# Gated decay cross-attention with head normalisation and a block-quantised SiLU feed-forward

A Trainium2 kernel in raw Bass, and a series of changes to it. Each change is traced through the code, then its result is given.

After a setup phase for gates, transposed queries and quantised weights, the kernel works on 32 halves of four sequences each. Every engine runs the same 39 software-pipelined steps, in which each stage takes the half that lies its lag (`SUMS` to `LAST`) behind the step number: eight steps are unrolled, a `Fori` covers steps 8 to 31 (8 to 29 on the sync queue), and the remaining steps, unrolled again, drain the pipeline. The sync queue loads and stores, TensorE does the products and transposes into PSUM, ScalarE does `Exp`, `Tanh` and copies, VectorE does the normalisers, statistics and block scales, and Pool does the powers, the residual add and the subtraction that ends the rounding onto the grid. Some buffers are doubled by the parity `u.p`, while others such as `attw`, `xg` and `hg` are single. Cumulative semaphores, waited on with counts worked out from `Half.n` or `Half.k`, order producers and consumers.

## The inputs

The reference program's inputs, by name, type and shape:

~~~text
x: float32 [128, 64, 128]
ctx_1024: float32 [128, 64, 128]
L0_xattn_igate_kernel: float32 [384, 8]
L0_xattn_igate_bias: float32 [8]
L0_xattn_fgate_kernel: float32 [384, 8]
L0_xattn_fgate_bias: float32 [8]
L0_xattn_outnorm_weight: float32 [8, 16]
L0_ffn_w_gate: float32 [352, 128]
L0_ffn_w_up: float32 [352, 128]
L0_ffn_w_down: float32 [128, 352]
~~~

## The kernel

This version passes the check below. Parts that the changes do not touch are left out, as marked.

~~~python
from contextlib import ExitStack
import numpy as np
import concourse.bass as bass
from concourse import mybir
F32 = mybir.dt.float32
BF16 = mybir.dt.bfloat16
U16 = mybir.dt.uint16
ALU = mybir.AluOpType
ACT = mybir.ActivationFunctionType
AX = mybir.AxisListType
P = 128
B, S, E = 128, 64, 128
NH, DH = 8, 16
I = 352
IP = 384
BLK = 16
TOK = B * S
TILES = TOK // P
HB = 4
NHALF = B // HB
H4 = NH // 2
CH = 4
NCHUNK = TILES // CH
XB = E // BLK
IB = I // BLK
WB = 72
KD = 82
SUMS, HEADS, LN2, GATE, QUANT_H, DOWN, LAST = 1, 2, 3, 4, 5, 6, 7
LN_EPS = 1e-5
HEAD_EPS = 1e-6
NORM_EPS = 1e-6
MASKED = -1e30
EXP_MASK = 0x7F80
HALF_BIT = 0x0040
TO_ZERO = 1.0 - 2.0 ** -23
class Half:
    def __init__(self, k, p):
        self.k, self.p = k, p
    @property
    def n(self):
        return self.k * 2 + self.p
    def back(self, lag):
        q = self.p - lag
        return Half(self.k + q // 2, q % 2)
def wait(eng, sem, value):
    if isinstance(value, int) and value <= 0:
        return
    eng.wait_ge(sem, value)
def xattn_ffn(nc, x, ctxT, ig_kernel, ig_bias, fg_kernel, fg_bias, outnorm_w, w_gate, w_up, w_down, out):
    with ExitStack() as ctx:
        def sb(name, shape, dt=F32):
            return ctx.enter_context(nc.sbuf_tensor(name, shape, dt))
        def sem(name):
            return ctx.enter_context(nc.semaphore(name))
        gates_dram = nc.dram_tensor("gates_scratch", [2 * NH, TOK], F32, kind="Internal").ap()
        a_dram = nc.dram_tensor("a_scratch", [H4, 3, 16, 8, 2, S], BF16, kind="Internal").ap()
        m_dram = nc.dram_tensor("m_scratch", [2, 3, 16, 8, H4, S], BF16, kind="Internal").ap()
        x_all = sb("x_all", [P, TILES, E])
        qT_all = sb("qT_all", [P, TOK])
        em_all = sb("em_all", [P, TILES, NH])
        ident = sb("ident", [P, P])
# ... lines 62 to 75 left out
        D = [sb(f"D{t}", [P, 2, H4 * S]) for t in range(2)]
        C = [sb(f"C{p}", [P, 2, 2, H4 * S]) for p in range(2)]
        vbd = [sb(f"vbd{p}", [P, HB, NH, DH + 1]) for p in range(2)]
        sq = sb("sq", [P, 2, NH, DH])
        ss = sb("ss", [P, 2 * NH])
        nrm = sb("nrm", [P, 2, NH])
# ... lines 82 to 88 left out
        fac = sb("fac", [P, 2 * NH])
        att = sb("att", [P, 2, NH, DH])
        attw = sb("attw", [P, 2, E])
        stats = sb("stats", [P, CH, 6])
# ... lines 93 to 122 left out
        with ExitStack() as early:
            def esb(name, shape, dt=F32):
                return early.enter_context(nc.sbuf_tensor(name, shape, dt))
# ... lines 126 to 149 left out
        ps = [ctx.enter_context(nc.psum_tensor(f"ps{i}", [P, 512], F32)) for i in range(8)]
        LG = [ps[0], ps[1]]
        LD = ps[2]
        V = ps[3]
        DN = V[:, 0:2 * P]
        G = ps[4]
        GG, GU = ps[5], ps[6]
        TR = ps[7]
# ... lines 158 to 189 left out
        s_lg = sem("logits_ready")
        s_c = sem("c_done")
        s_v = sem("v_ready")
        s_vev = sem("v_copied")
        s_pv = sem("pv_done")
        s_sq = sem("squares_done")
        s_n = sem("normaliser_step")
        s_ss = sem("square_sums_done")
        s_head = sem("head_scale_step")
        s_att = sem("attention_scaled")
        s_attw = sem("attention_weighted")
        s_x1 = sem("x1_done")
        s_ln = sem("ln2_vector_step")
        s_lnp = sem("ln2_pool_step")
        s_xqv = sem("x_quant_vector_step")
        s_xg = sem("x_grid_done")
        s_xq = sem("xq_done")
        s_xtr = sem("xq_transposed")
        s_xev = sem("xqT_copied")
        s_gu = sem("gate_up_ready")
        s_th = sem("tanh_done")
        s_tg = sem("silu_done")
        s_h = sem("h_done")
        s_hqv = sem("h_quant_vector_step")
        s_hg = sem("h_grid_done")
        s_hq = sem("hq_done")
        s_htr = sem("hq_transposed")
        s_hev = sem("hqT_copied")
        s_dn = sem("down_ready")
        s_out = sem("out_made")
        s_st = [sem(f"out_stored{p}") for p in range(2)]
        LOADS = 4 + 8 + 2
        FILLS = 42
        NQV = 8
        def in_loop(eng, step):
            for s in range(8):
                step(Half(s // 2, s % 2), s)
            with eng.Fori(4, NHALF // 2) as i:
                step(Half(i, 0), None)
                step(Half(i, 1), None)
            for s in range(NHALF, NHALF + LAST):
                step(Half(s // 2, s % 2), s)
        def active(s, lag):
            return s is None or 0 <= s - lag < NHALF
        block = ctx.enter_context(nc.Block())
        @block.sync
        def _(sp):
            xt = x.rearrange("(t p) e -> p t e", p=P)
            for i in range(8):
                sp.dma_start(x_all[:, 8 * i:8 * i + 8, :], xt[:, 8 * i:8 * i + 8, :]).then_inc(s_x[i], 16)
                if i == 0:
                    for g, (kern, bias) in enumerate(((ig_kernel, ig_bias), (fg_kernel, fg_bias))):
                        sp.dma_start(gk[:, g], kern.rearrange("(c p) h -> p c h", p=P)).then_inc(s_gk, 16)
                    sp.wait_ge(s_wzero, 2)
                    for g, (kern, bias) in enumerate(((ig_kernel, ig_bias), (fg_kernel, fg_bias))):
                        for j in range(4):
                            r = 32 * j + NH * g
                            sp.dma_start(gate_bias[r:r + NH, :],
                                         bias.rearrange("(h o) -> h o", o=1)).then_inc(s_gk, 16)
                    sp.dma_start(wn_row[:, :], outnorm_w.rearrange("h d -> (h d)").partition_broadcast(P)
                                 ).then_inc(s_gk, 16)
            for g, w in enumerate((w_gate, w_up)):
                for c in range(3):
                    n = min(P, I - c * P)
                    at = (3 * g + c) * XB
                    sp.dma_start(wall[0:n, at:at + XB, :],
                                 w[c * P:c * P + n, :].rearrange("n (b d) -> n b d", d=BLK)).then_inc(s_w, 16)
            sp.dma_start(wall[:, 6 * XB:6 * XB + IB, :],
                         w_down.rearrange("n (b d) -> n b d", d=BLK)).then_inc(s_w, 16)
            def store_gates(r):
                sp.wait_ge(s_gev, r + 1)
                for j in range(4):
                    cols = bass.ds(r * (4 * CH * P) + j * CH * P, CH * P)
                    sp.dma_start(gates_dram[:, cols], g_row[32 * j:32 * j + 2 * NH, :]).then_inc(s_gst, 16)
            with sp.Fori(0, NCHUNK // 4) as r:
                store_gates(r)
            sp.wait_ge(s_gst, NCHUNK * 16)
            rows = gates_dram.rearrange("g (b c) -> (g b) c", b=16)
            sp.dma_start(gi[:].rearrange("p a s -> p (a s)"), rows[0:P, :]).then_inc(s_gld, 16)
            sp.dma_start(gf[:].rearrange("p a s -> p (a s)"), rows[P:2 * P, :]).then_inc(s_gld, 16)
            for which in range(2):
                sp.wait_ge(s_parts, which + 1)
                for hd in range(NH):
                    src = parts[which][16 * hd:16 * hd + 16]
                    for part in range(3):
                        if which == 0:
                            dst = a_dram[hd // 2, part, :, :, hd % 2, :]
                        else:
                            dst = m_dram[hd % 2, part, :, :, hd // 2, :]
                        sp.dma_start(dst, src[:, part]).then_inc(s_am, 16)
            sp.wait_ge(s_am, 48 * 16)
            for j in range(4):
                sp.wait_ge(s_qst[j], NCHUNK // 4 * 16)
            sp.wait_ge(s_fill, FILLS)
            kT_v = ctxT.rearrange("e (n b s) -> e n b s", b=HB, s=S)
            q_v = qT_all[:].rearrange("e (n b s) -> e n b s", b=HB, s=S)
            a_v = a_dram.rearrange("a p x y t s -> (a p) (x y t s)")
            m_v = m_dram.rearrange("t p x y a s -> (t p) (x y a s)")
            out_v = out.rearrange("(t p) e -> p t e", p=P)
            def load(u):
                wait(sp, s_v, u.n - 1)
                for j in range(4):
                    for h2 in range(2):
                        r = 32 * j + 16 * h2
                        sp.dma_start(kTm[u.p][r:r + 16, :, h2, :],
                                     kT_v[r:r + 16, bass.ds(u.n, 1)].rearrange("e o b s -> e (o b) s")
                                     ).then_inc(s_ld[u.p], 16)
                    r = 32 * j
                    sp.dma_start(qbd[u.p][r:r + 32, :, j, :],
                                 q_v[r:r + 32, bass.ds(u.n, 1)].rearrange("e o b s -> e (o b) s")
                                 ).then_inc(s_ld[u.p], 16)
                sp.dma_start(dl[u.p][64:76].rearrange("r b c -> r (b c)"),
                             a_v[:, bass.ds(u.n * (HB * 2 * S), HB * 2 * S)]).then_inc(s_ld[u.p], 16)
                sp.dma_start(dr[u.p][76:82].rearrange("r b c -> r (b c)"),
                             m_v[:, bass.ds(u.n * (HB * H4 * S), HB * H4 * S)]).then_inc(s_ld[u.p], 16)
            def store(u):
                sp.wait_ge(s_out, u.n + 1)
                sp.dma_start(out_v[:, bass.ds(u.n * 2, 2), :], out_sb[u.p][:]).then_inc(s_st[u.p], 16)
            load(Half(0, 0))
            def step(u, s):
                if active(s, -1):
                    load(u.back(-1))
                if active(s, LAST):
                    store(u.back(LAST))
            for s in range(8):
                step(Half(s // 2, s % 2), s)
            with sp.Fori(4, NHALF // 2 - 1) as i:
                step(Half(i, 0), None)
                step(Half(i, 1), None)
            for s in range(NHALF - 2, NHALF + LAST):
                step(Half(s // 2, s % 2), s)
            for p in range(2):
                sp.wait_ge(s_st[p], 16 * (NHALF // 2))
        @block.gpsimd
        def _(pool):
            g = nc.gpsimd
            g.memset(wall[:], 0.0).then_inc(s_wzero, 1)
            g.memset(gate_bias[:], 0.0).then_inc(s_wzero, 1)
            g.memset(wq_gate[:], 0.0).then_inc(s_fill, 1)
            g.memset(wkv_gate[:], 0.0).then_inc(s_fill, 1)
            g.memset(neg_half[:], -0.5).then_inc(s_fill, 1)
            g.memset(ln_eps[:], LN_EPS).then_inc(s_fill, 1)
            g.memset(head_eps[:], HEAD_EPS).then_inc(s_fill, 1)
            g.memset(ident[:], 0.0).then_inc(s_fill, 1)
            g.memset(center[:], 1.0 / DH).then_inc(s_fill, 1)
            pool.wait_ge(s_fill, 7)
            g.affine_select(out=ident[:], in_=ident[:], compare_op=ALU.not_equal, fill=1.0, base=0,
                            pattern=[[-1, P]], channel_multiplier=1).then_inc(s_const, 1)
            cv = center[:].rearrange("p (h d) -> p h d", d=DH)
            g.affine_select(out=cv, in_=cv, compare_op=ALU.is_ge, fill=0.0, base=0,
                            pattern=[[-DH, NH], [0, DH]], channel_multiplier=1).then_inc(s_fill, 1)
            pool.wait_ge(s_fill, 8)
            g.affine_select(out=cv, in_=cv, compare_op=ALU.is_ge, fill=0.0, base=DH - 1,
                            pattern=[[DH, NH], [0, DH]], channel_multiplier=-1).then_inc(s_fill, 1)
            pool.wait_ge(s_fill, 9)
            pool.wait_ge(s_const, 1)
            g.tensor_tensor(center[:], ident[:], center[:], ALU.subtract).then_inc(s_fill, 1)
            g.memset(keep[:], 1.0).then_inc(s_fill, 1)
            g.memset(drop[:], 0.0).then_inc(s_fill, 1)
# ... lines 349 to 352 left out
            def fill(ins):
                nonlocal filled
                ins.then_inc(s_fill, 1)
                filled += 1
                pool.wait_ge(s_fill, filled)
# ... lines 358 to 372 left out
                top = dr[p][0:64].rearrange("r b (a s) -> r (b a) s", s=S)
                low = dr[p][64:96].rearrange("r b (a s) -> r b a s", s=S)
                fill(g.memset(dr[p][0:64], 0.0))
                fill(g.memset(dr[p][64:96], 1.0))
                fill(g.affine_select(out=top, in_=top, compare_op=ALU.is_ge, fill=MASKED, base=0,
                                     pattern=[[0, HB * H4], [1, S]], channel_multiplier=-1))
                fill(g.affine_select(out=low, in_=low, compare_op=ALU.is_ge, fill=0.0, base=0,
                                     pattern=[[0, HB], [-3, H4], [0, S]], channel_multiplier=1))
                fill(g.affine_select(out=low, in_=low, compare_op=ALU.is_ge, fill=0.0, base=2,
                                     pattern=[[0, HB], [3, H4], [0, S]], channel_multiplier=-1))
            def chunk_rstd(c):
                pool.wait_ge(s_mv, (c + 1) * CH)
                g.tensor_tensor(var_x[:], mv[:, :, 1], ln_eps[:, 0:CH], ALU.add).then_inc(s_vx, 1)
                pool.wait_ge(s_vx, c + 1)
                g.tensor_tensor(rstd_x[:], var_x[:], neg_half[:, 0:CH], ALU.pow).then_inc(s_rstd, 1)
            with pool.Fori(0, NCHUNK) as c:
                chunk_rstd(c)
            def head_scale(u):
                pool.wait_ge(s_n, 4 * u.n + 4)
                g.tensor_tensor(rn2[:], rn[:], rn[:], ALU.mult).then_inc(s_head, 1)
                pool.wait_ge(s_ss, u.n + 1)
                pool.wait_ge(s_head, 5 * u.n + 1)
                g.tensor_tensor(var_s[:], ss[:], rn2[:], ALU.mult).then_inc(s_head, 1)
                pool.wait_ge(s_head, 5 * u.n + 2)
                g.tensor_tensor(var_e[:], var_s[:], head_eps[:], ALU.add).then_inc(s_head, 1)
                pool.wait_ge(s_head, 5 * u.n + 3)
                g.tensor_tensor(rstd_h[:], var_e[:], neg_half[:, 0:16], ALU.pow).then_inc(s_head, 1)
                pool.wait_ge(s_head, 5 * u.n + 4)
                wait(pool, s_att, u.n)
                g.tensor_tensor(fac[:], rstd_h[:], rn[:], ALU.mult).then_inc(s_head, 1)
            def residual(u):
                pool.wait_ge(s_att, u.n + 1)
                wait(pool, s_x1, u.n)
                g.tensor_tensor(attw[:], att[:].rearrange("p t h d -> p t (h d)"),
                                wn_row[:].unsqueeze(1).broadcast_to([P, 2, E]), ALU.mult).then_inc(s_attw, 1)
                pool.wait_ge(s_attw, u.n + 1)
                xa = x_all[:, bass.ds(u.n * 2, 2), :]
                g.tensor_tensor(xa, xa, attw[:], ALU.add).then_inc(s_x1, 1)
            def ln2_rstd(u):
                pool.wait_ge(s_ln, 6 * u.n + 4)
                g.tensor_tensor(var_x[:, 0:2], mv[:, 0:2, 1], ln_eps[:, 0:2], ALU.add).then_inc(s_lnp, 1)
                pool.wait_ge(s_lnp, 2 * u.n + 1)
                g.tensor_tensor(rstd_x[:, 0:2], var_x[:, 0:2], neg_half[:, 0:2], ALU.pow).then_inc(s_lnp, 1)
            def x_grid(u):
                pool.wait_ge(s_xqv, NQV * u.n + NQV)
                wait(pool, s_xq, u.n)
                g.tensor_tensor(xg[:], xs[u.p][:], xw[u.p][:], ALU.subtract).then_inc(s_xg, 1)
                pool.wait_ge(s_xg, u.n + 1)
                wait(pool, s_xtr, u.n - 1)
                g.tensor_tensor(xq[u.p][:].rearrange("p t (b d) -> p (t b) d", d=BLK), xg[:],
                                xscale[u.p][:].unsqueeze(2).broadcast_to([P, 2 * XB, BLK]),
                                ALU.mult).then_inc(s_xq, 1)
            def h_grid(u):
                pool.wait_ge(s_hqv, NQV * u.n + NQV)
                wait(pool, s_hq, 2 * u.n)
                g.tensor_tensor(hg[:], hs[u.p][:], hw[u.p][:], ALU.subtract).then_inc(s_hg, 1)
                pool.wait_ge(s_hg, u.n + 1)
                wait(pool, s_htr, 2 * u.n - 2)
                for t in range(2):
                    g.tensor_tensor(hq[u.p][:, t, 0:I].rearrange("p (b d) -> p b d", d=BLK),
                                    hg[:, t * IB:(t + 1) * IB, :],
                                    hscale[u.p][:, t * IB:(t + 1) * IB].unsqueeze(2).broadcast_to([P, IB, BLK]),
                                    ALU.mult).then_inc(s_hq, 1)
            def step(u, s):
                if active(s, HEADS):
                    head_scale(u.back(HEADS))
                if active(s, LN2):
                    ln2_rstd(u.back(LN2))
                if active(s, HEADS):
                    residual(u.back(HEADS))
                if active(s, QUANT_H):
                    h_grid(u.back(QUANT_H))
                if active(s, LN2):
                    x_grid(u.back(LN2))
            in_loop(pool, step)
        @block.scalar
        def _(act):
            a = nc.scalar
            def copy_qT(r, j):
                c = r * 4 + j
                act.wait_ge(s_qtr, c + 1)
                wait(act, s_gp, r)
                wait(act, s_qst[j], r * 16)
                a.activation(qT_c[j][:], ps[j % 2][:], ACT.Copy).then_inc(s_qev, 1)
                act.wait_ge(s_qev, c + 1)
                act.dma_start(qT_all[:, bass.ds(c * (CH * P), CH * P)], qT_c[j][:]).then_inc(s_qst[j], 16)
            def copy_gates(r):
                act.wait_ge(s_gp, r + 1)
                wait(act, s_gst, r * 64)
                a.activation(g_row[:], ps[2][:], ACT.Identity, bias=gate_bias[:]).then_inc(s_gev, 1)
# ... lines 463 to 465 left out
            def gates_round(r, more):
                for j in range(4):
                    copy_qT(r, j)
                copy_gates(r)
                if more:
                    for j in range(4):
                        cols = bass.ds(r * (4 * CH * P) + (4 + j) * CH * P, CH * P)
                        act.dma_start(ctxT_c[j][:], ctxT[:, cols]).then_inc(s_ctxc[j], 16)
            gates_round(0, True)
            with act.Fori(1, NCHUNK // 4 - 1) as r:
                gates_round(r, True)
            gates_round(NCHUNK // 4 - 1, False)
# ... lines 478 to 493 left out
            def exp_d(u, t):
                act.wait_ge(s_logd, 2 * u.n + t + 1)
                wait(act, s_c, 2 * u.n + t - 1)
                a.activation(D[t][:].rearrange("p b c -> p (b c)"), LD[:], ACT.Exp).then_inc(s_exp, 1)
            def copy_v(u):
                act.wait_ge(s_v, u.n + 1)
                wait(act, s_pv, 2 * u.n - 2)
                a.activation(vbd[u.p][:].rearrange("p b h d -> p (b h) d")[:, :, 0:DH],
                             V[:].rearrange("p (g d) -> p g d", d=DH), ACT.Copy).then_inc(s_vev, 1)
            def squares(u):
                act.wait_ge(s_pv, 2 * u.n + 2)
                wait(act, s_ss, u.n)
                gv = G[:, 0:272].rearrange("p (g d) -> p g d", d=DH + 1)[:, :, 0:DH]
                a.activation(sq[:].rearrange("p t h d -> p (t h) d"), gv, ACT.Square,
                             scale=0.25).then_inc(s_sq, 1)
            def copy_xqT(u):
                act.wait_ge(s_xtr, u.n + 1)
                wait(act, s_gu, 2 * u.n)
                a.activation(xqT[:].rearrange("p t n -> p (t n)"), TR[:, 0:2 * P], ACT.Copy).then_inc(s_xev, 1)
            def tanh_gate(u, t):
                act.wait_ge(s_gu, 2 * u.n + t + 1)
                wait(act, s_tg, 2 * u.n + t - 1)
                a.activation(th[t][:], GG[:, 0:I], ACT.Tanh, scale=0.5).then_inc(s_th, 1)
            def copy_hqT(u, t):
                act.wait_ge(s_htr, 2 * u.n + t + 1)
                wait(act, s_dn, u.n)
                a.activation(hqT[t][:].rearrange("p c n -> p (c n)"), TR[:, 0:IP], ACT.Copy).then_inc(s_hev, 1)
            def step(u, s):
                if active(s, HEADS):
                    squares(u.back(HEADS))
                if active(s, 0):
                    exp_d(u, 0)
                if active(s, DOWN):
                    copy_hqT(u.back(DOWN), 0)
                if active(s, GATE):
                    copy_xqT(u.back(GATE))
                if active(s, 0):
                    exp_d(u, 1)
                if active(s, DOWN):
                    copy_hqT(u.back(DOWN), 1)
                if active(s, GATE):
                    tanh_gate(u.back(GATE), 0)
                if active(s, 0):
                    copy_v(u)
                if active(s, GATE):
                    tanh_gate(u.back(GATE), 1)
            in_loop(act, step)
        @block.vector
        def _(dve):
# ... lines 543 to 549 left out
            def norm_chunk(c, j2):
# ... lines 551 to 560 left out
                for t in range(CH):
                    v.tensor_scalar(q_tok[j2][:, t, :],
                                    x_all[:, bass.ds(c * CH + t, 1), :].rearrange("p o e -> p (o e)"),
                                    mv[:, t, 0:1], rstd_x[:, t:t + 1], ALU.subtract, ALU.mult).then_inc(s_q, 1)
            for i in range(8):
                dve.wait_ge(s_x[i], 16)
# ... lines 567 to 571 left out
            def link(ins):
                nonlocal k
                k += 1
                ins.then_inc(s_wchain, 1)
                dve.wait_ge(s_wchain, k)
            link(v.tensor_reduce(wmax[:], wall[:], AX.X, ALU.max, apply_absolute_value=True))
            link(v.tensor_scalar(wscale[:], wmax[:], 1.0 / 6.0, 1e-12, ALU.mult, ALU.max))
            link(v.reciprocal(winv[:], wscale[:]))
            link(v.tensor_scalar(wmax[:], winv[:], TO_ZERO, None, ALU.mult))
            link(v.tensor_tensor(wy[:], wall[:], wmax[:].unsqueeze(2).broadcast_to(wb), ALU.mult))
            wtop = wy[:].rearrange("p b d -> p (b d)").bitcast(U16)[:, 1:2 * WB * BLK:2]
            link(v.tensor_scalar(wv[:].rearrange("p b d -> p (b d)").bitcast(U16), wtop, EXP_MASK, HALF_BIT,
                                 ALU.bitwise_and, ALU.bitwise_or))
            link(v.tensor_scalar(ww[:], wv[:], 1.5, 2.0 ** 22, ALU.max, ALU.mult))
            link(v.tensor_tensor(wall[:], wy[:], ww[:], ALU.add))
            link(v.tensor_tensor(wy[:], wall[:], ww[:], ALU.subtract))
            link(v.tensor_tensor(wall[:], wy[:], wscale[:].unsqueeze(2).broadcast_to(wb), ALU.mult))
            dve.wait_ge(s_ga, 3)
            v.scalar_tensor_tensor(out=lf[:], in0=gf[:], scalar=0.0, in1=gt[:], op0=ALU.min,
# ... lines 591 to 594 left out
            v.tensor_tensor_scan(cs[:].rearrange(flat), keep[:].rearrange(flat), lf[:].rearrange(flat), 0.0,
                                 ALU.mult, ALU.add).then_inc(s_gd, 1)
            dve.wait_ge(s_gd, 2)
            v.tensor_tensor(av[:], gi[:], cs[:], ALU.subtract).then_inc(s_gd, 1)
            dve.wait_ge(s_gd, 3)
            v.tensor_tensor_scan(mx[:].rearrange(flat), drop[:].rearrange(flat), av[:].rearrange(flat), 0.0,
                                 ALU.add, ALU.max).then_inc(s_gd, 1)
            dve.wait_ge(s_gd, 4)
            v.tensor_tensor(res[:], cs[:], mx[:], ALU.add).then_inc(s_gd, 1)
            n = 5
            for which, src in ((0, av), (1, mx)):
                pt = parts[which]
                if which == 1:
                    v.tensor_scalar(lf[:], mx[:], -1.0, None, ALU.mult).then_inc(s_gd, 1)
                    n += 1
                    dve.wait_ge(s_gd, n)
                    src = lf
                v.tensor_copy(pt[:, 0], src[:]).then_inc(s_gd, 1)
                dve.wait_ge(s_gd, n + 1)
                v.tensor_tensor(cs[:], src[:], pt[:, 0], ALU.subtract).then_inc(s_gd, 1)
                dve.wait_ge(s_gd, n + 2)
                v.tensor_copy(pt[:, 1], cs[:]).then_inc(s_gd, 1)
                dve.wait_ge(s_gd, n + 3)
                v.tensor_tensor(gi[:], cs[:], pt[:, 1], ALU.subtract).then_inc(s_gd, 1)
                dve.wait_ge(s_gd, n + 4)
                v.tensor_copy(pt[:, 2], gi[:]).then_inc(s_parts, 1)
                n += 4
            dve.wait_ge(s_emev, 4)
            def c_product(u, t):
                dve.wait_ge(s_exp, 2 * u.n + t + 1)
                dve.wait_ge(s_lg, 2 * u.n + t + 1)
                wait(dve, s_pv, 2 * u.n + t - 3)
                v.scalar_tensor_tensor(out=C[u.p][:, t].rearrange("p b c -> p (b c)"), in0=LG[t][:],
                                       scalar=DH ** -0.5, in1=D[t][:].rearrange("p b c -> p (b c)"),
                                       op0=ALU.mult, op1=ALU.mult).then_inc(s_c, 1)
            def normaliser(u):
                dve.wait_ge(s_sq, u.n + 1)
                nv = G[:, 0:272].rearrange("p (t h d) -> p t h d", h=NH, d=DH + 1)[:, :, :, DH]
                v.scalar_tensor_tensor(out=nrm[:], in0=nv, scalar=-1.0, in1=em_all[:, bass.ds(u.n * 2, 2), :],
                                       op0=ALU.mult, op1=ALU.max).then_inc(s_n, 1)
                dve.wait_ge(s_n, 4 * u.n + 1)
                v.tensor_tensor(nrm2[:], nv, nrm[:], ALU.max).then_inc(s_n, 1)
                dve.wait_ge(s_n, 4 * u.n + 2)
                v.tensor_scalar(nrm_e[:], nrm2[:].rearrange("p t h -> p (t h)"), NORM_EPS, None,
                                ALU.add).then_inc(s_n, 1)
                dve.wait_ge(s_n, 4 * u.n + 3)
                wait(dve, s_head, 5 * u.n)
                v.reciprocal(rn[:], nrm_e[:]).then_inc(s_n, 1)
            def square_sums(u):
                v.tensor_reduce(ss[:], sq[:].rearrange("p t h d -> p (t h) d"), AX.X, ALU.add).then_inc(s_ss, 1)
            def scale_heads(u):
                dve.wait_ge(s_head, 5 * u.n + 5)
                wait(dve, s_attw, u.n)
                gv = G[:, 0:272].rearrange("p (g d) -> p g d", d=DH + 1)[:, :, 0:DH]
                v.tensor_tensor(att[:].rearrange("p t h d -> p (t h) d"), gv,
                                fac[:].unsqueeze(2).broadcast_to([P, 2 * NH, DH]), ALU.mult).then_inc(s_att, 1)
            def ln2_stats(u):
                dve.wait_ge(s_x1, u.n + 1)
                for t in range(2):
                    v.bn_stats(stats[:, t, :], x_all[:, bass.ds(u.n * 2 + t, 1), :].rearrange("p o e -> p (o e)")
                               ).then_inc(s_ln, 1)
            def ln2_aggregate(u):
                for t in range(2):
                    v.bn_aggr(mv[:, t, :], stats[:, t, :]).then_inc(s_ln, 1)
            def ln2_apply(u):
                dve.wait_ge(s_lnp, 2 * u.n + 2)
                for t in range(2):
                    v.tensor_scalar(xn[:, t, :],
                                    x_all[:, bass.ds(u.n * 2 + t, 1), :].rearrange("p o e -> p (o e)"),
                                    mv[:, t, 0:1], rstd_x[:, t:t + 1], ALU.subtract, ALU.mult).then_inc(s_ln, 1)
            def quantise(u, sm, src, mxv, scale, inv, inv_z, y, vv, w, s_, blocks, free_sem):
                at = NQV * u.n
                v.tensor_reduce(mxv[:], src, AX.X, ALU.max, apply_absolute_value=True).then_inc(sm, 1)
                dve.wait_ge(sm, at + 1)
                wait(dve, free_sem[0], free_sem[1])
                v.tensor_scalar(scale[:], mxv[:], 1.0 / 6.0, 1e-12, ALU.mult, ALU.max).then_inc(sm, 1)
                dve.wait_ge(sm, at + 2)
                v.reciprocal(inv[:], scale[:]).then_inc(sm, 1)
                dve.wait_ge(sm, at + 3)
                v.tensor_scalar(inv_z[:], inv[:], TO_ZERO, None, ALU.mult).then_inc(sm, 1)
                dve.wait_ge(sm, at + 4)
                v.tensor_tensor(y[:], src, inv_z[:].unsqueeze(2).broadcast_to([P, blocks, BLK]),
                                ALU.mult).then_inc(sm, 1)
                dve.wait_ge(sm, at + 5)
                top = y[:].rearrange("p b d -> p (b d)").bitcast(U16)[:, 1:2 * blocks * BLK:2]
# ... lines 680 to 682 left out
                v.tensor_scalar(w[:].rearrange("p b d -> p (b d)"), vv[:], 1.5, 2.0 ** 22, ALU.max,
                                ALU.mult).then_inc(sm, 1)
            def x_quant(u):
                dve.wait_ge(s_ln, 6 * u.n + 6)
                quantise(u, s_xqv, xn[:].rearrange("p t (b d) -> p (t b) d", d=BLK), xmax, xscale[u.p], xinv,
                         xinv_z, xy, xv, xw[u.p], xs[u.p], 2 * XB, (s_xq, u.n - 1))
                dve.wait_ge(s_xqv, NQV * u.n + 7)
                v.tensor_tensor(xs[u.p][:], xy[:], xw[u.p][:], ALU.add).then_inc(s_xqv, 1)
            def h_quant(u):
                dve.wait_ge(s_h, 2 * u.n + 2)
                quantise(u, s_hqv, h[u.p][:].rearrange("p t (b d) -> p (t b) d", d=BLK), hmax, hscale[u.p], hinv,
                         hinv_z, hy, hv, hw[u.p], hs[u.p], 2 * IB, (s_hq, 2 * u.n - 2))
                dve.wait_ge(s_hqv, NQV * u.n + 7)
                v.tensor_tensor(hs[u.p][:], hy[:], hw[u.p][:], ALU.add).then_inc(s_hqv, 1)
            def silu_mul(u, t):
                dve.wait_ge(s_th, 2 * u.n + t + 1)
                v.scalar_tensor_tensor(out=tg[t][:], in0=th[t][:], scalar=1.0, in1=GG[:, 0:I],
                                       op0=ALU.add, op1=ALU.mult).then_inc(s_tg, 1)
                dve.wait_ge(s_tg, 2 * u.n + t + 1)
                wait(dve, s_hqv, NQV * (u.n - 1) if not isinstance(u.n, int) else max(0, NQV * (u.n - 1)))
                v.scalar_tensor_tensor(out=h[u.p][:, t, :], in0=tg[t][:], scalar=0.5, in1=GU[:, 0:I],
                                       op0=ALU.mult, op1=ALU.mult).then_inc(s_h, 1)
            def final_add(u):
                dve.wait_ge(s_dn, u.n + 1)
                wait(dve, s_st[u.p], 16 * u.k)
                v.tensor_tensor(out_sb[u.p][:], x_all[:, bass.ds(u.n * 2, 2), :],
                                DN.rearrange("p (t e) -> p t e", e=E), ALU.add).then_inc(s_out, 1)
            def step(u, s):
                if active(s, LN2):
                    ln2_stats(u.back(LN2))
                if active(s, LAST):
                    final_add(u.back(LAST))
                if active(s, LN2):
                    dve.wait_ge(s_ln, 6 * u.back(LN2).n + 2)
                if active(s, HEADS):
                    normaliser(u.back(HEADS))
                    square_sums(u.back(HEADS))
                if active(s, LN2):
                    ln2_aggregate(u.back(LN2))
                if active(s, 0):
                    c_product(u, 0)
                if active(s, HEADS):
                    scale_heads(u.back(HEADS))
                if active(s, LN2):
                    ln2_apply(u.back(LN2))
                if active(s, QUANT_H):
                    h_quant(u.back(QUANT_H))
                if active(s, 0):
                    c_product(u, 1)
                if active(s, LN2):
                    x_quant(u.back(LN2))
                if active(s, GATE):
                    silu_mul(u.back(GATE), 0)
                    silu_mul(u.back(GATE), 1)
            in_loop(dve, step)
        @block.tensor
        def _(pe):
# ... lines 740 to 760 left out
            gates_round(0)
            with pe.Fori(1, NCHUNK // 4) as r:
                gates_round(r)
            pe.wait_ge(s_wchain, 10)
# ... lines 765 to 778 left out
            def logits(u, t):
# ... lines 780 to 785 left out
                mm.then_inc(s_logd, 1)
                wait(pe, s_c, 2 * u.n + t - 1)
                for b in range(2):
                    mm = te.matmul(LG[t][:, b * 256:(b + 1) * 256],
                                   kTm[u.p][:, 2 * t + b].rearrange("p h s -> p (h s)"),
                                   qbd[u.p][:, 2 * t + b].rearrange("p h s -> p (h s)"), start=True, stop=True)
                mm.then_inc(s_lg, 1)
            def centred_v(u):
                wait(pe, s_vev, u.n)
                if not isinstance(u.n, int) or u.n > LAST - 1:
                    pe.wait_ge(s_out, u.n - (LAST - 1))
                for tb in range(HB):
                    mm = te.matmul(V[:, tb * P:(tb + 1) * P], kTm[u.p][:, tb].rearrange("p h s -> p (h s)"),
                                   center[:], start=True, stop=True)
                mm.then_inc(s_v, 1)
            def sums(u, t):
                pe.wait_ge(s_c, 2 * u.n + t + 1)
                if t == 0:
                    pe.wait_ge(s_vev, u.n + 1)
                    wait(pe, s_att, u.n)
                for a4 in range(H4):
                    for b in range(2):
                        at = t * 136 + a4 * 34
                        mm = te.matmul(G[64 * b:64 * b + 64, at:at + 34], C[u.p][:, t, b, a4 * S:(a4 + 1) * S],
                                       vbd[u.p][:, 2 * t + b, 2 * a4:2 * a4 + 2, :].rearrange("p h d -> p (h d)"),
                                       start=True, stop=True)
                mm.then_inc(s_pv, 1)
            def x_turn(u, s):
                pe.wait_ge(s_xq, u.n + 1)
                if active(s, DOWN):
                    pe.wait_ge(s_hev, 2 * (u.n - (DOWN - GATE)) + 1)
                wait(pe, s_xev, u.n)
                for t in range(2):
                    tr = te.transpose(TR[:, t * P:(t + 1) * P], xq[u.p][:, t, :], ident[:])
                tr.then_inc(s_xtr, 1)
            def gate_up(u, t):
                pe.wait_ge(s_xev, u.n + 1)
                wait(pe, s_h, 2 * u.n + t)
                te.matmul(GG[:, 0:I], xqT[:, t, :], wT[:, 0, 0:I], start=True, stop=True)
                te.matmul(GU[:, 0:I], xqT[:, t, :], wT[:, 1, 0:I], start=True, stop=True).then_inc(s_gu, 1)
            def h_turn(u, t, s):
                pe.wait_ge(s_hq, 2 * u.n + t + 1)
                wait(pe, s_hev, 2 * u.n + t)
                x_before = t if active(s, GATE) else 1
                last_x = u.n + (DOWN - GATE) - 1 + x_before
                wait(pe, s_xev, min(last_x + 1, NHALF) if isinstance(last_x, int) else last_x + 1)
                for c in range(3):
                    tr = te.transpose(TR[:, c * P:(c + 1) * P], hq[u.p][:, t, c * P:(c + 1) * P], ident[:])
                tr.then_inc(s_htr, 1)
            def down(u):
                pe.wait_ge(s_hev, 2 * u.n + 2)
                v_before = u.n + DOWN + 1
                pe.wait_ge(s_vev, min(v_before, NHALF) if isinstance(v_before, int) else v_before)
                wait(pe, s_out, u.n)
                for t in range(2):
                    for c in range(3):
                        mm = te.matmul(DN[:, t * P:(t + 1) * P], hqT[t][:, c, :], wdT[:, c, :],
                                       start=(c == 0), stop=(c == 2))
                mm.then_inc(s_dn, 1)
            def step(u, s):
                if active(s, 0):
                    logits(u, 0)
                if active(s, DOWN):
                    h_turn(u.back(DOWN), 0, s)
                if active(s, 0):
                    logits(u, 1)
                if active(s, GATE):
                    x_turn(u.back(GATE), s)
                if active(s, DOWN):
                    h_turn(u.back(DOWN), 1, s)
                if active(s, 0):
                    centred_v(u)
                if active(s, GATE):
                    gate_up(u.back(GATE), 0)
                if active(s, SUMS):
                    sums(u.back(SUMS), 0)
                    sums(u.back(SUMS), 1)
                if active(s, GATE):
                    gate_up(u.back(GATE), 1)
                if active(s, DOWN):
                    down(u.back(DOWN))
            in_loop(pe, step)
def kernel(x, ctx_1024, L0_xattn_igate_kernel, L0_xattn_igate_bias, L0_xattn_fgate_kernel,
           L0_xattn_fgate_bias, L0_xattn_outnorm_weight, L0_ffn_w_gate, L0_ffn_w_up, L0_ffn_w_down):
    import concourse.bacc as bacc
    from concourse.bass_utils import run_bass_kernel_spmd
    arrays = {
# ... lines 873 to 884 left out
    args = [nc.dram_tensor(n, a.shape, mybir.dt.from_np(a.dtype), kind="ExternalInput").ap()
            for n, a in arrays.items()]
    out = nc.dram_tensor("out", (TOK, E), F32, kind="ExternalOutput").ap()
# ... lines 888 to 891 left out
~~~

## The check

Each version is built for the chip and then run in the instruction-level simulator with its race detector on. The run must end, and the outputs must be finite and agree with the reference within bounds. A version can fail by a data race (a PSUM bank conflict among them), a semaphore race, a deadlock, NaN or inf, wrong values, a read of memory that it has not written, or a refusal by the build. The simulator fills memory that was never written with NaN and refuses most reads of bytes that still belong to an earlier tile.

## Change 1, to the kernel above

~~~diff
--- before.py
+++ after.py
@@ -26,6 +26,7 @@
 WB = 72
 KD = 82
 SUMS, HEADS, LN2, GATE, QUANT_H, DOWN, LAST = 1, 2, 3, 4, 5, 6, 7
+PEEL = 10
 LN_EPS = 1e-5
 HEAD_EPS = 1e-6
 NORM_EPS = 1e-6
@@ -222,9 +223,9 @@
         FILLS = 42
         NQV = 8
         def in_loop(eng, step):
-            for s in range(8):
+            for s in range(PEEL):
                 step(Half(s // 2, s % 2), s)
-            with eng.Fori(4, NHALF // 2) as i:
+            with eng.Fori(PEEL // 2, NHALF // 2) as i:
                 step(Half(i, 0), None)
                 step(Half(i, 1), None)
             for s in range(NHALF, NHALF + LAST):
@@ -311,9 +312,9 @@
                     load(u.back(-1))
                 if active(s, LAST):
                     store(u.back(LAST))
-            for s in range(8):
+            for s in range(PEEL):
                 step(Half(s // 2, s % 2), s)
-            with sp.Fori(4, NHALF // 2 - 1) as i:
+            with sp.Fori(PEEL // 2, NHALF // 2 - 1) as i:
                 step(Half(i, 0), None)
                 step(Half(i, 1), None)
             for s in range(NHALF - 2, NHALF + LAST):
~~~

The change introduces `PEEL = 10` and uses it so that every engine unrolls ten steps in Python and starts its `Fori` at 5 instead of 4. Two things are to be checked: whether every engine, the sync queue included, runs each step exactly once, and whether steps 8 and 9, now with integer `Half.n`, take the same `active` branches and wait counts as the loop body.

`in_loop` runs `range(PEEL)`, steps 0 to 9. `eng.Fori(PEEL // 2, NHALF // 2)` has `i` from 5 to 15 with two steps a trip, steps 10 to 31, and `range(NHALF, NHALF + LAST)` gives 32 to 38. The sync queue runs 0 to 9, then `i` from 5 to 14, steps 10 to 29, then 30 to 38. Both lists hold 39 steps with no gap and no repeat. Step 10 is `Half(5, 0)`, so the parity `u.p` still alternates.

For `s` of 8 and 9, `s - lag` over lags -1 to 7 lies between 1 and 10, inside 0 to 31. Every `active` is true, as it is for `None`. `centred_v` has `u.n` of 8 and 9, above `LAST - 1`, and waits for 2 and 3 on `s_out`, which is `u.n - (LAST - 1)`. In `h_turn` and `down` the `min` with 32 does not bite. In `silu_mul` the `max` returns 24 and 32. `final_add` at step 8 has `u.k` of 0, and the skipped wait would have asked for 0. The counts are the loop's own.

Verdict: it passes the check.

Result: the version passed the check.

## Change 2, to the kernel above

~~~diff
--- before.py
+++ after.py
@@ -402,7 +402,6 @@
                 g.tensor_tensor(fac[:], rstd_h[:], rn[:], ALU.mult).then_inc(s_head, 1)
             def residual(u):
                 pool.wait_ge(s_att, u.n + 1)
-                wait(pool, s_x1, u.n)
                 g.tensor_tensor(attw[:], att[:].rearrange("p t h d -> p t (h d)"),
                                 wn_row[:].unsqueeze(1).broadcast_to([P, 2, E]), ALU.mult).then_inc(s_attw, 1)
                 pool.wait_ge(s_attw, u.n + 1)
~~~

The change removes from `residual` the wait on `s_x1` that stood before the multiply writing `attw`. Two things are to be checked: whether the previous half's add into `x_all` has finished reading `attw` before that multiply overwrites it, and whether the `s_ln` wait in `ln2_rstd` precedes `residual` with a sufficient count in the first steps, the `Fori` and the last steps.

`residual` for half n runs in step n+2, and the add that reads `attw` for half n-1 was issued in step n+1. In Pool's `step`, `ln2_rstd(u.back(LN2))` stands before `residual(u.back(HEADS))`, so half n-1 passes `pool.wait_ge(s_ln, 6 * u.n + 4)` first. Earlier halves supply 6(n-1) increments. The next four come from the `bn_stats` and `bn_aggr` pairs of half n-1, which VectorE issues after `dve.wait_ge(s_x1, u.n + 1)`, a count of n. The n-th increment of `s_x1` is the completion of that add, so `attw` has been read before the multiply starts.

In step 2 `residual` takes half 0, which has no earlier reader, and `ln2_rstd` is not active. In step 3 `ln2_rstd` waits for 4 ahead of half 1. In the `Fori` both calls are always active, one half apart. In step 33 `ln2_rstd` takes half 30 and waits for 184 ahead of `residual` for half 31, the last one. The sufficient count stands ahead of every overwrite.

Verdict: it passes the check.

Result: the version passed the check.

## Change 3, to the kernel above

~~~diff
--- before.py
+++ after.py
@@ -415,7 +415,6 @@
                 g.tensor_tensor(rstd_x[:, 0:2], var_x[:, 0:2], neg_half[:, 0:2], ALU.pow).then_inc(s_lnp, 1)
             def x_grid(u):
                 pool.wait_ge(s_xqv, NQV * u.n + NQV)
-                wait(pool, s_xq, u.n)
                 g.tensor_tensor(xg[:], xs[u.p][:], xw[u.p][:], ALU.subtract).then_inc(s_xg, 1)
                 pool.wait_ge(s_xg, u.n + 1)
                 wait(pool, s_xtr, u.n - 1)
~~~

The change removes from `x_grid` the wait on `s_xq` that stood before the subtraction writing `xg`. Two things are to be checked: whether the previous half's multiply into `xq` has finished reading the single buffer `xg` before the subtraction overwrites it, and whether that order also holds in the last steps, where `exp_d` and `c_product` no longer run.

`x_grid` for half n runs in step n+3, and the multiply that reads `xg` for half n-1 was issued on Pool in step n+2. Earlier in step n+3, `ln2_rstd` issues its add into `var_x` and then `pool.wait_ge(s_lnp, 2 * u.n + 1)`. Former halves supply 2n increments, so the wait needs this very add to complete. The Trainium skill's "GPSIMD Engine Reference" states that an instruction completes when all eight cores are done with it, and that a core starts one instruction after finishing its share of the one before. Completion of the add therefore shows that the multiply has finished reading `xg`, and the subtraction stands behind that wait.

`exp_d` and `c_product` end with step 31. Steps 32, 33 and 34 run `x_grid` for halves 29, 30 and 31. `ln2_rstd` has the same guard, `active(s, LN2)`, and the same half, so it runs first in each of these steps with counts 59, 61 and 63. The order uses Pool's own semaphore and nothing from the stages that have stopped.

Verdict: it passes the check.

Result: the version passed the check.

## Change 4, on top of change 1

~~~diff
--- before.py
+++ after.py
@@ -223,9 +223,9 @@
         FILLS = 42
         NQV = 8
         def in_loop(eng, step):
-            for s in range(PEEL):
+            for s in range(8):
                 step(Half(s // 2, s % 2), s)
-            with eng.Fori(PEEL // 2, NHALF // 2) as i:
+            with eng.Fori(4, NHALF // 2) as i:
                 step(Half(i, 0), None)
                 step(Half(i, 1), None)
             for s in range(NHALF, NHALF + LAST):
~~~

The change puts `in_loop` back to eight unrolled steps and a `Fori` from 4, while the sync queue keeps its ten steps from `PEEL`. Two things are to be checked: whether `load` and `store` on the sync queue cover the same halves, once each, as the other engines' steps, and whether waits on `s_v` and `s_out` name the same counts from unrolled steps as from the loop.

The sync queue first issues `load(Half(0, 0))`. Its steps are 0 to 9, then `i` from 5 to 14 for 10 to 29, then 30 to 38. `load` takes half s+1 while that is below 32, so steps 0 to 30 load halves 1 to 31. `store` takes half s-7, so steps 7 to 38 store halves 0 to 31. The other engines run 0 to 7, then `i` from 4 to 15 for 8 to 31, then 32 to 38. Both sides handle each of the 32 halves once.

Steps 8 and 9 now differ in form between the two sides, as steps 30 and 31 already did. On the sync queue, step 8 loads half 9 behind `s_v` of 8 and stores half 1 behind `s_out` of 2. Step 9 loads half 10 behind 9 and stores half 2 behind 3. With `i` of 4, `Half(i, 0).back(-1)` gives n of 9 and `back(LAST)` gives n of 1, the same numbers from an expression. Semaphores count completions cumulatively, so where one queue's loop begins does not change what another queue waits for.

Verdict: it passes the check.

Result: the version passed the check.

## Change 5, on top of change 3

~~~diff
--- before.py
+++ after.py
@@ -402,7 +402,6 @@
                 g.tensor_tensor(fac[:], rstd_h[:], rn[:], ALU.mult).then_inc(s_head, 1)
             def residual(u):
                 pool.wait_ge(s_att, u.n + 1)
-                wait(pool, s_x1, u.n)
                 g.tensor_tensor(attw[:], att[:].rearrange("p t h d -> p t (h d)"),
                                 wn_row[:].unsqueeze(1).broadcast_to([P, 2, E]), ALU.mult).then_inc(s_attw, 1)
                 pool.wait_ge(s_attw, u.n + 1)
@@ -423,7 +422,6 @@
                                 ALU.mult).then_inc(s_xq, 1)
             def h_grid(u):
                 pool.wait_ge(s_hqv, NQV * u.n + NQV)
-                wait(pool, s_hq, 2 * u.n)
                 g.tensor_tensor(hg[:], hs[u.p][:], hw[u.p][:], ALU.subtract).then_inc(s_hg, 1)
                 pool.wait_ge(s_hg, u.n + 1)
                 wait(pool, s_htr, 2 * u.n - 2)
~~~

The change removes two more Pool waits: the one on `s_x1` before `residual` writes `attw`, and the one on `s_hq` before `h_grid` writes `hg`. Two things are to be checked: whether the previous half's add has finished reading `attw` before it is overwritten, and whether both of the previous half's multiplies into `hq` have finished reading `hg` before the subtraction overwrites it.

For half n, `residual` runs in step n+2 after `ln2_rstd` for half n-1 has waited for 6(n-1)+4 on `s_ln`. VectorE gives the last four of those increments only after `dve.wait_ge(s_x1, u.n + 1)`, a count of n, so the add that read `attw` is complete. This holds through half 31 in step 33.

`h_grid` for half n runs in step n+5. Through half 30, `x_grid` stands between two calls and waits on `s_xg` for a subtraction issued after the multiplies that read `hg`. In step 35 Pool runs only `h_grid` for half 30, because 35-3 is 32. In step 36 the subtraction for half 31 has only `s_hqv` of 256 before it. `h_quant` for half 31 waits for `s_hq` of 60, halves 0 to 29; half 30's multiplies give 61 and 62, and its `s_hg` wait covers only its own subtraction.

The write of `hg` is unordered with half 30's reads. On a chip each core finishes its share of one instruction before the next and owns the same partitions in both, so only the race detector's rule is broken.

Verdict: it fails with a data race.

Result: the version failed with a data race.

~~~text
RaceCondition: Single-core race (core 0)
WRITE(hg) without proper synchronization with prior op READ(hg) which is Pool instruction #526, but this WRITE is only synchronized with Pool instructions through #525.
Prior Instruction I-1028 :  PL TensorTensor wait:S[hq_transposed]>=58 out=[dt.float32@hq0_set:[[768, 128], [1, 352]]] in=[dt.bfloat16@hg_set:[[704, 128], [1, 352]], dt.float32@hscale0_set:[[44, 128], [1, 22], [0, 16]]] op=AluOpType.mult  update:S[hq_done]++1
Current Instruction I-1031 :  PL TensorTensor wait:S[h_quant_vector_step]>=256 out=[dt.bfloat16@hg_set:[[704, 128], [1, 704]]] in=[dt.float32@hs1_set:[[704, 128], [1, 704]], dt.bfloat16@hw1_set:[[704, 128], [1, 704]]] op=AluOpType.subtract  update:S[h_grid_done]++1
~~~

## Change 6, on top of change 4

~~~diff
--- before.py
+++ after.py
@@ -223,9 +223,9 @@
         FILLS = 42
         NQV = 8
         def in_loop(eng, step):
-            for s in range(8):
+            for s in range(PEEL):
                 step(Half(s // 2, s % 2), s)
-            with eng.Fori(4, NHALF // 2) as i:
+            with eng.Fori(PEEL // 2, NHALF // 2) as i:
                 step(Half(i, 0), None)
                 step(Half(i, 1), None)
             for s in range(NHALF, NHALF + LAST):
@@ -312,9 +312,9 @@
                     load(u.back(-1))
                 if active(s, LAST):
                     store(u.back(LAST))
-            for s in range(PEEL):
+            for s in range(8):
                 step(Half(s // 2, s % 2), s)
-            with sp.Fori(PEEL // 2, NHALF // 2 - 1) as i:
+            with sp.Fori(4, NHALF // 2 - 1) as i:
                 step(Half(i, 0), None)
                 step(Half(i, 1), None)
             for s in range(NHALF - 2, NHALF + LAST):
~~~

The change moves the ten-step unrolling to `in_loop`, whose `Fori` now starts at `PEEL // 2`, and returns the sync queue to eight steps and a `Fori` from 4. Two things are to be checked: whether each engine runs every half exactly once under its own bounds, and whether the integer-only branches in `centred_v`, `h_turn`, `down` and `silu_mul` give steps 8 and 9 the loop's wait counts.

The engines under `in_loop` run steps 0 to 9, then `i` from 5 to 15 for 10 to 31, then 32 to 38. The sync queue runs 0 to 7, then `sp.Fori(4, NHALF // 2 - 1)` with `i` from 4 to 14 for 8 to 29, then 30 to 38. Each list names all 39 steps once, so each stage meets halves 0 to 31 once. `load` covers 1 to 31 after the initial half 0, and `store` covers 0 to 31 in steps 7 to 38.

In steps 8 and 9 `centred_v` has `u.n` of 8 and 9, both above 6, and waits on `s_out` for 2 and 3, the loop's `u.n - (LAST - 1)`. `h_turn` has halves 2 and 3; `active(s, GATE)` is true, so `x_before` is `t` and the `s_xev` counts are 4+t and 5+t, under the cap of 32. `down` waits on `s_vev` for 9 and 10, also uncapped. `silu_mul` has halves 4 and 5, and `max(0, NQV * (u.n - 1))` gives 24 and 32, the value of the unguarded expression. All four branches yield the loop's counts.

Verdict: it passes the check.

Result: the version passed the check.
